# Reworked handling of the last four node blocks: early root products, block assembly in the free PSUM bank, direct count transposes, and a new engine order in the kernel's tail

A Trainium2 kernel in raw Bass, reviewed for correctness before it was run.

## The reference

~~~python
import numpy as np
import jax
import jax.numpy as jnp
def _softmax(x, axis=-1):
    return jax.nn.softmax(x, axis=axis)
def _gelu(x):
    return jax.nn.gelu(x, approximate=True)
def _silu(x):
    return jax.nn.silu(x)
def _sigmoid(x):
    return jax.nn.sigmoid(x)
def _layernorm(x, axis=-1, eps=1e-05):
    m = jnp.mean(x, axis=axis, keepdims=True)
    v = jnp.var(x, axis=axis, keepdims=True)
    return (x - m) / jnp.sqrt(v + eps)
def _scatter_add(tgt, idx, src, axis=0):
    return tgt.at[idx].add(src)
def _segment_sum(src, seg, n):
    return jax.ops.segment_sum(src, seg, n)
kernel_name = 'mk_gnn_preln_d1_gnn_r8_cac31f'
def setup_inputs(seed: int=0):
    np.random.seed(seed)
    _w = jnp.asarray
    def _rec_inputs():
        import jax
        import jax.numpy as jnp
        _gk = jax.random.key(seed)
        x = -0.0003713 + 1 * jax.random.normal(jax.random.fold_in(_gk, 1), (6250, 128), jnp.float32)
        _s = jax.random.randint(jax.random.fold_in(_gk, 2), (50000,), 0, 6250, jnp.int32)
        _d = jax.random.randint(jax.random.fold_in(_gk, 3), (50000,), 0, 6250, jnp.int32)
        _loop = jnp.arange(6250, dtype=jnp.int32)
        src = jnp.concatenate([_s, _d, _loop])
        dst = jnp.concatenate([_d, _s, _loop])
        _o = jnp.argsort(dst, stable=True)
        src = src[_o]
        dst = dst[_o]
        edge_type_8 = jax.random.randint(jax.random.fold_in(_gk, 12), (106250,), 0, 8, jnp.int32)
        return (x, src, dst, edge_type_8)
    x, src, dst, edge_type_8 = _rec_inputs()
    def _L0_gnn_setup():
        import jax, jax.numpy as jnp
        import numpy as np
        N_NODES = 12500
        N_EDGES = 75000
        DIM = 128
        NUM_RELS = 8
        key = jax.random.key(seed)
        k_x, k_ei, k_et, k_w, k_root = jax.random.split(key, 5)
        x = jax.random.normal(k_x, (N_NODES, DIM), dtype=jnp.float32)
        edge_index = jax.random.randint(k_ei, (2, N_EDGES), 0, N_NODES, dtype=jnp.int64)
        edge_type = jax.random.randint(k_et, (N_EDGES,), 0, NUM_RELS, dtype=jnp.int64)
        W = jax.random.normal(k_w, (NUM_RELS, DIM, DIM), dtype=jnp.float32) * 0.05
        W_root = jax.random.normal(k_root, (DIM, DIM), dtype=jnp.float32) * 0.05
        bias = jnp.zeros((DIM,), dtype=jnp.float32)
        return {'x': x, 'W': W, 'W_root': W_root, 'bias': bias, 'edge_index': edge_index, 'edge_type': edge_type}
    _L0_gnn_all = _L0_gnn_setup()
    _L0_gnn_in = {k: v for k, v in _L0_gnn_all.items() if k in ('W', 'W_root', 'bias')}
    del _L0_gnn_all
    return {'x': x, 'src': src, 'dst': dst, 'edge_type_8': edge_type_8, 'L0_gnn_W': _L0_gnn_in['W'], 'L0_gnn_W_root': _L0_gnn_in['W_root'], 'L0_gnn_bias': _L0_gnn_in['bias']}
def reference(x, src, dst, edge_type_8, L0_gnn_W, L0_gnn_W_root, L0_gnn_bias):
    import jax
    import jax.numpy as jnp
    def _L0_gnn_ref(x, W, W_root, bias, edge_index, edge_type):
        import jax, jax.numpy as jnp
        import numpy as np
        N_NODES = 12500
        N_EDGES = 75000
        DIM = 128
        NUM_RELS = 8
        src = edge_index[0]
        dst = edge_index[1]
        n = x.shape[0]
        num_rels = W.shape[0]
        x_j = x[src]
        out = x @ W_root + bias
        for r in range(num_rels):
            m = (edge_type == r).astype(x.dtype)
            msg = x_j @ W[r] * m[:, None]
            agg = jax.ops.segment_sum(msg, dst, num_segments=n)
            cnt = jax.ops.segment_sum(m, dst, num_segments=n)
            out = out + agg / jnp.maximum(cnt, 1.0)[:, None]
        return out
    edge_index = jnp.stack([src, dst])
    h = jnp.maximum(_layernorm(x, axis=-1), 0.0)
    x = x + _L0_gnn_ref(h, L0_gnn_W, L0_gnn_W_root, L0_gnn_bias, edge_index, edge_type_8)
    return x
_drawn_inputs = setup_inputs
def setup_inputs(seed=0):
    import zlib
    import numpy as np
    out = dict(_drawn_inputs(seed))
    spreads = {'L0_gnn_bias': (0.0, 0.1)}
    factors = {}
    for name, (base, spread) in spreads.items():
        noise = np.random.default_rng([zlib.crc32(name.encode()), seed]).standard_normal(out[name].shape)
        drawn = base * np.exp(spread * noise) if base else spread * noise
        out[name] = jnp.asarray(drawn.astype(out[name].dtype))
    for name, factor in factors.items():
        out[name] = (out[name] * factor).astype(out[name].dtype)
    return out
~~~

## The kernel before

This version passed the check below.

Parts that the change does not touch are left out, as marked.

~~~python
from contextlib import ExitStack
from math import ceil, floor, sqrt
import numpy as np
import concourse.bass as bass
from concourse import mybir
P = 128
F = 128
R = 8
N = 6250
E = 106250
WHOLE = 48
SPARE = 5
RAW = P + SPARE
TILES = WHOLE + ceil((E - WHOLE * P) / RAW)
GT = 3
GROUPS = 5
IT = GT * GROUPS
BLK = 116
ITERS = ceil(TILES / IT)
BLOCKS = ceil(N / BLK)
LAG = 2
GALL = ceil(TILES / GT)
ENDG = (ITERS - 1) * GROUPS
LASTB = range(BLOCKS - LAG - 1, BLOCKS)
ENDB = LASTB[0] - 1
ENDI = ITERS - 2
EARLY = ENDI * GROUPS
LASTN = N - (BLOCKS - 1) * BLK
LC = N // P
REST = N - P * LC
REST_CUTS = (0, REST // 16 * 16, REST)
NORM_CUTS = [0, 4] + list(range(10, 47, 6)) + [LC + 1]
NORM_STEPS = len(NORM_CUTS) - 1
LOADS = 6
CH = BLOCKS // LOADS
BLK_CUTS = (0, BLK // 16 * 16, BLK)
RING = 5
LIVE = 4
SEG = BLK * R
RC = 126
RG = RC // GT
CHUNKS = ceil(TILES / RC)
ROWS_L = TILES - (CHUNKS - 1) * RC
PAD_DST = N
PAD_TYPE = 31
EPS = 1e-5
NODES_PER_TILE = N * RAW / E
FLAT = 6.0
PLACES = 8
# ... lines 50 to 55 left out
EDGES_L = E - start_of(TILES - 1)
WINDOWS = [window(j) for j in range(GT)]
WINN = WINDOWS[-1][1]
WIN = WINN * R
OHW = max(b - a for a, b in WINDOWS) * R
SPAN = RING * BLK
TRASH = ceil(BLOCKS * SEG / P) * P
INV_STEPS = 3
ADDS = R + 1
VW = F + 4
XG = 8
AHEAD = LAG + 3
ZERO_CUTS = [0, 3200, 4800, 6400, 8000, 2 * R * (SPAN + WINN)]
ZERO_STEPS = len(ZERO_CUTS) - 1
H_STORES = 16 * (NORM_STEPS + len(REST_CUTS) - 1)
NODE_BITS = 13
NOWHERE = 1023
HOLE = float(NOWHERE << NODE_BITS)
LOOPS = 16
SLOTS = 32
ABOVE = 4096.0
LOOP_FLAG = 1024.0
PARTS = ((0, 1), (1, 2), (3, 2), (5, 2))
PART_GROUPS = [c0 * RG for c0, n in PARTS]
PART_FROM = 3
PART_ITERS = 4
STATICS = PART_FROM + PART_ITERS * (len(PARTS) - 1) + 2
CHECKS = 4 * len(PARTS) + 5
RAW_TILES = ceil(E / P)
RAW_LAST = E - (RAW_TILES - 1) * P
assert WINN == 32 and BLOCKS == ITERS and GALL * GT == TILES and GALL == ENDG + 2 and CH * LOADS == BLOCKS
assert XG * GT > IT and XG <= 2 * GROUPS and N < 1 << NODE_BITS and WHOLE >= XG * GT and RC % GT == 0 and ROWS_L % GT == 0
def rgcn(nc, x, src, dst, etype, w, w_root, bias, out):
    f32, bf16, i32 = mybir.dt.float32, mybir.dt.bfloat16, mybir.dt.int32
    ALU, ACT, AX = mybir.AluOpType, mybir.ActivationFunctionType, mybir.AxisListType
    table = nc.dram_tensor("h_table", [N, F], f32, kind="Internal").ap()
    sums = nc.dram_tensor("segment_sums", [TRASH + P, VW], f32, kind="Internal").ap()
    with ExitStack() as ctx:
        def sb(name, shape, dt=f32):
            return ctx.enter_context(nc.sbuf_tensor(name, shape, dt))
        def pb(name, shape, dt=f32):
            return ctx.enter_context(nc.psum_tensor(name, shape, dt))
        def sem(name):
            return ctx.enter_context(nc.semaphore(name))
# ... lines 100 to 148 left out
        cnt = sb("cnt", [BLK, R])
        unflag = sb("unflag", [BLK, R])
        cnt1 = sb("cnt1", [BLK, R])
        inv = sb("inv", [BLK, R])
        h_own = sb("h_own", [P, F])
        hT = sb("hT", [P, BLK])
        even = sb("even", [BLK, F])
        w_sb = sb("w_sb", [P, R, F])
        wr_sb = sb("wr_sb", [P, F])
        bias_sb = sb("bias_sb", [1, F])
        ident = sb("ident", [P, P])
        ones = sb("ones", [P, P])
        ones_bf = sb("ones_bf", [P, P], bf16)
# ... lines 162 to 198 left out
        acc = pb("acc", [P, GROUPS, 2, 256])
        fin = pb("fin", [P, 2, 512])
        zp = pb("zp", [P, 512])
        own_part = fin[:, 0, 0:R // 2 * BLK].rearrange("p (r n) -> p r n", r=R // 2)
        cntT = zp[0:BLK, P:P + R]
        ownT = zp[:, 256:256 + BLK]
        src0_in, consts_in = sem("src0_in"), sem("consts_in")
        edges_in = [sem("src_in"), sem("dst_in"), sem("type_in")]
        x_in = [sem(f"x_in{c}") for c in range(NORM_STEPS)]
        pads, ident_made, iota_made, laps_made, low_made, rows_made = (
            sem("pads"), sem("ident_made"), sem("iota_made"), sem("laps_made"), sem("low_made"), sem("rows_made"))
        eps_made, ones_made, zeros_made, ring_cleared, top_made = (
            sem("eps_made"), sem("ones_made"), sem("zeros_made"), sem("ring_cleared"), sem("top_made"))
# ... lines 212 to 231 left out
        fold_done, summed, cnt_taken, slot_clear = sem("fold_done"), sem("summed"), sem("cnt_taken"), sem("slot_clear")
        own_h, own_T, own_sb, own_part_made, blk_made = (
            sem("own_h"), sem("own_T"), sem("own_sb"), sem("own_part_made"), sem("blk_made"))
        cnt_T, cnt_sb, inv_step = sem("cnt_T"), sem("cnt_sb"), sem("inv_step")
        z_low, z_root, z_high = sem("z_low"), sem("z_root"), sem("z_high")
        term_added, y_ready, stored = sem("term_added"), sem("y_ready"), sem("stored")
        check_step, bad_ready, bad_sum, flag_ready = sem("check_step"), sem("bad_ready"), sem("bad_sum"), sem("flag_ready")
        g_zeroed, g_added, g_step, g_const = sem("g_zeroed"), sem("g_added"), sem("g_step"), sem("g_const")
        g_edges, g_padded = sem("g_edges"), sem("g_padded")
        g_idx_ready, g_gathered, g_keys, g_spread = sem("g_idx_ready"), sem("g_gathered"), sem("g_keys"), sem("g_spread")
        g_eq_ready, g_summed, g_put_ready, g_put_written = (
            sem("g_eq_ready"), sem("g_summed"), sem("g_put_ready"), sem("g_put_written"))
        g_in, g_sums_in, g_means, g_T = sem("g_in"), sem("g_sums_in"), sem("g_means"), sem("g_T")
        g_own, g_own_T, g_own_sb, g_means_sb, g_z, g_y, g_stored = (
            sem("g_own"), sem("g_own_T"), sem("g_own_sb"), sem("g_means_sb"), sem("g_z"), sem("g_y"), sem("g_stored"))
        block = ctx.enter_context(nc.Block())
        def static(i, value=0):
            return isinstance(i, int) and i == value
        def tiles_in(i, q):
# ... lines 251 to 259 left out
        def part_at(i, q, step_i, step_q):
            if not isinstance(i, int) or q != step_q:
                return None
            part, rest = divmod(i - PART_FROM - step_i, PART_ITERS)
            return part + 1 if rest == 0 and 0 <= part < len(PARTS) - 1 else None
        def terms_before(b):
            return (ADDS - 1) * b + (max(0, b - ENDB) if isinstance(b, int) else 0)
        def settled(eng):
            eng.sem_inc(passed, 1)
        def run_iterations(eng, iteration, end, before_loop=lambda: None):
            for i in range(0, STATICS):
                iteration(i)
            before_loop()
# ... lines 273 to 278 left out
        fin_flat = fin[:, :, :].rearrange("p a w -> p (a w)")
        lapsT = fin_flat[0:1, 0:GALL]
        src0T = zp[:, 0:WHOLE]
        wordsT = acc_flat[:, 1536:1536 + 2 * RC]
        loopsT = acc_flat[0:GT * SLOTS, 0:2 * RG]
        badT = acc_flat[0:1, 1024:1025]
        heads_of = ident[0:RC, 0:RC].rearrange("p (g j) -> p g j", j=GT)
        @block.sync
        def _(sp):
            def rows_of(v, t, rows, chunks, w, step=RAW):
                ap = [[step, rows], [1, w]] if chunks is None else [[step, rows], [RC * step, chunks], [1, w]]
                return bass.AP(v.tensor, start_of(t), ap)
            def chunks(a, v):
                w, done = RAW + (a == 1), edges_in[a]
                sp.dma_start(e_rows_i[0:WHOLE, a, 0, 0:w], rows_of(v, 0, WHOLE, None, w, P)).then_inc(done, 16)
                sp.dma_start(e_rows_i[WHOLE:RC, a, 0, 0:w], rows_of(v, WHOLE, RC - WHOLE, None, w)).then_inc(done, 16)
                sp.dma_start(e_rows_i[:, a, 1:CHUNKS - 1, 0:w], rows_of(v, RC, RC, CHUNKS - 2, w)).then_inc(done, 16)
                sp.dma_start(e_rows_i[0:ROWS_L - 1, a, CHUNKS - 1, 0:w],
                             rows_of(v, RC * (CHUNKS - 1), ROWS_L - 1, None, w)).then_inc(done, 16)
                sp.dma_start(e_rows_i[ROWS_L - 1:ROWS_L, a, CHUNKS - 1, 0:EDGES_L],
                             rows_of(v, TILES - 1, 1, None, EDGES_L)).then_inc(done, 16)
            x_rows = x[0:P * LC, :].rearrange("(p c) f -> p c f", c=LC)
            table_rows = table[0:P * LC, :].rearrange("(p c) f -> p c f", c=LC)
            def load_x(k):
                at = slice(NORM_CUTS[k], min(NORM_CUTS[k + 1], LC))
                sp.dma_start(x_all[:, at, :], x_rows[:, at, :]).then_inc(x_in[k], 16)
                if k == NORM_STEPS - 1:
                    for a, e in zip(REST_CUTS[:-1], REST_CUTS[1:]):
                        sp.dma_start(x_all[a:e, LC, :], x[P * LC + a:P * LC + e, :]).then_inc(x_in[k], 16)
            sp.dma_start(src0_rows_i[:, :], src[0:WHOLE * P].rearrange("(t e) -> t e", e=P)).then_inc(src0_in, 16)
            load_x(0)
# ... lines 310 to 318 left out
            for k in range(NORM_STEPS):
                at = slice(NORM_CUTS[k], min(NORM_CUTS[k + 1], LC))
                sp.wait_ge(h_ready, NORM_CUTS[k + 1])
                sp.dma_start(table_rows[:, at, :], h_all[:, at, :]).then_inc(h_stored, 16)
            for a, e in zip(REST_CUTS[:-1], REST_CUTS[1:]):
                sp.dma_start(table[P * LC + a:P * LC + e, :], h_all[a:e, LC, :]).then_inc(h_stored, 16)
            sp.dma_start(w_sb[:, :, :], w.rearrange("r k n -> k r n")).then_inc(consts_in, 16)
            sp.dma_start(wr_sb[:, :], w_root).then_inc(consts_in, 16)
            sp.dma_start(bias_sb[:, :], bias.rearrange("(a n) -> a n", a=1)).then_inc(consts_in, 16)
            sp.wait_ge(h_stored, H_STORES)
            for step, (dest, rows, done) in enumerate(((h_all, table, h_blocks_in), (x_all, x, x_blocks_in))):
                for c in range(LOADS):
# ... lines 331 to 333 left out
                    for a, e in zip(BLK_CUTS[:-1], BLK_CUTS[1:]):
                        sp.dma_start(dest[a:e, c * CH:c * CH + full, :], blocks[a:e, :, :]).then_inc(done, 16)
                sp.wait_ge(pads, 6)
                sp.dma_start(dest[0:LASTN, BLOCKS - 1, :], rows[(BLOCKS - 1) * BLK:N, :]).then_inc(done, 16)
            def store(b, n):
                sp.wait_ge(y_ready, b + 1)
                sp.dma_start(out[bass.ds(b * BLK, n), :],
                             x_all[0:n, bass.ds(b, 1), :].rearrange("p a f -> p (a f)")).then_inc(stored, 16)
            with sp.Fori(0, BLOCKS - 1) as b:
                store(b, BLK)
            store(BLOCKS - 1, LASTN)
            sp.wait_ge(stored, 16 * BLOCKS)
            sp.wait_ge(flag_ready, 1)
            general = sp.value_load(flag[0:1, 0:1], min_val=0, max_val=1)
            with sp.If(general):
                sp.dma_start(sums.rearrange("(p a) c -> p a c", p=P),
                             zeros[:, 0:VW].unsqueeze(1).to_broadcast([P, (TRASH + P) // P, VW])).then_inc(g_zeroed, 16)
                def edges(t, n, before):
                    if before is not None:
                        sp.wait_ge(g_added, before)
                    for to, v in ((g_src, src), (g_dst, dst), (g_typ, etype)):
                        sp.dma_start(to[0:n, :], v[bass.ds(t * P, n)].rearrange("(e a) -> e a", a=1)).then_inc(g_edges, 16)
                edges(0, P, None)
                with sp.Fori(1, RAW_TILES - 1) as t:
# ... lines 358 to 372 left out
                block_io(BLOCKS - 1, LASTN, 16 * (BLOCKS - 1))
                sp.wait_ge(g_stored, 16 * BLOCKS)
                settled(sp)
        @block.gpsimd
        def _(pool):
            nc.gpsimd.memset(ident[:, :], 0.0).then_inc(ident_made, 1)
            pool.wait_ge(ident_made, 1)
            nc.gpsimd.affine_select(out=ident[:, :], in_=ident[:, :], compare_op=ALU.not_equal, fill=1.0,
                                    base=0, pattern=[[-1, P]], channel_multiplier=1).then_inc(ident_made, 1)
            for a, v in ((0, 0), (1, PAD_DST), (2, PAD_TYPE)):
                nc.gpsimd.memset(e_rows_i[:, a, CHUNKS - 1, :], v).then_inc(pads, 1)
            nc.gpsimd.memset(x_all[:, LC, :], 0.0).then_inc(pads, 1)
            for nodes in (x_all, h_all):
                nc.gpsimd.memset(nodes[:, BLOCKS - 1, :], 0.0).then_inc(pads, 1)
            nc.gpsimd.iota(iota[:, :], [[1, WIN]], base=0, channel_multiplier=0,
                           allow_small_or_imprecise_dtypes=True).then_inc(iota_made, 1)
            nc.gpsimd.iota(laps_at[:, :], [[1, 1]], base=SPAN, channel_multiplier=SPAN,
                           allow_small_or_imprecise_dtypes=True).then_inc(laps_made, 1)
            nc.gpsimd.iota(row_at[:, :], [[RC, CHUNKS]], base=0, channel_multiplier=1,
                           allow_small_or_imprecise_dtypes=True).then_inc(rows_made, 1)
            nc.gpsimd.iota(low[:, :], [[BLK, ITERS], [0, GROUPS]], base=-BLK, channel_multiplier=0,
                           allow_small_or_imprecise_dtypes=True).then_inc(low_made, 1)
            nc.gpsimd.memset(zeros[:, :], 0.0).then_inc(zeros_made, 1)
            nc.gpsimd.memset(ones[:, :], 1.0).then_inc(ones_made, 1)
            nc.gpsimd.memset(ones_bf[:, :], 1.0).then_inc(ones_made, 1)
            nc.gpsimd.memset(flags_bf[:, :], LOOP_FLAG).then_inc(ones_made, 1)
            def first_gathers(i):
                for j in range(IT):
# ... lines 401 to 449 left out
        def _(act):
# ... lines 451 to 526 left out
            def slot_of(b):
                return bass.ds((b % RING) * BLK, BLK)
            def take_counts(b, slot):
                act.wait_ge(summed, b + 1)
                if not static(b):
                    act.wait_ge(cnt_T, b)
                settled(act)
                nc.scalar.activation(cnt_row[:, :, :], ring[0:1, 1, :, slot], ACT.Copy).then_inc(cnt_taken, 1)
            def counts_to_sbuf(b):
                act.wait_ge(cnt_T, b + 1)
                if not static(b):
                    act.wait_ge(inv_step, INV_STEPS * b)
                settled(act)
                nc.scalar.activation(cnt[:, :], cntT, ACT.Copy).then_inc(cnt_sb, 1)
            def clear(b, slot, a):
                if a:
                    act.wait_ge(cnt_taken, b + 1)
                    settled(act)
                    act.wait_ge(own_part_made, 2 * b + 2)
                else:
                    act.wait_ge(blk_made, 2 * b + 2)
                settled(act)
                nc.scalar.activation(ring[:, a, :, slot], zeros[:, :].rearrange("p (r n) -> p r n", r=R),
                                     ACT.Copy).then_inc(slot_clear, 1)
            def iteration(i):
                b = block_of(i, LAG)
                slot = slot_of(b) if b is not None else None
                for q in range(GROUPS):
# ... lines 555 to 575 left out
                        if q == 4:
                            counts_to_sbuf(b)
                            clear(b, slot, 1)
                            clear(b, slot, 0)
                    if part_at(i, q, 3, 2) is not None:
                        words_to_sbuf(part_at(i, q, 3, 2))
                    if part_at(i, q, 3, 4) is not None:
                        keys_to_float(part_at(i, q, 3, 4))
            def end():
                b1, b2, b3 = LASTB
                stage(EARLY - 1, GROUPS - 1, GROUPS)
                own(ENDB)
                stage(EARLY, 0, GROUPS)
                take_counts(ENDB, slot_of(ENDB))
                stage(EARLY + 1, 1, GROUPS)
                own_to_sbuf(ENDB)
                counts_to_sbuf(ENDB)
                for b in LASTB:
                    own(b)
                    own_to_sbuf(b)
                    take_counts(b, slot_of(b))
                    counts_to_sbuf(b)
            def all_sources():
                act.wait_ge(src_ready, len(PARTS))
            run_iterations(act, iteration, end, all_sources)
            act.wait_ge(flag_ready, 1)
            general = act.value_load(flag[0:1, 0:1], min_val=0, max_val=1)
            with act.If(general):
                def block_h(b, n):
# ... lines 605 to 607 left out
                    nc.scalar.activation(h_own[0:BLK, :], h_all[0:BLK, bass.ds(b, 1), :].rearrange("p a f -> p (a f)"),
                                         ACT.Copy).then_inc(g_own, 1)
                    act.wait_ge(g_own_T, b + 1)
                    nc.scalar.activation(hT[:, 0:n], zp[:, 0:n], ACT.Copy).then_inc(g_own_sb, 1)
                    act.wait_ge(g_T, b + 1)
                    settled(act)
                    for r in range(R):
                        at = (r % (R // 2)) * BLK
                        nc.scalar.activation(blk[:, r, 0:n], fin[:, r // (R // 2), at:at + n], ACT.Copy).then_inc(g_means_sb, 1)
                block_h(0, BLK)
                with act.Fori(1, BLOCKS - 1) as b:
# ... lines 619 to 621 left out
        def _(dve):
# ... lines 623 to 633 left out
            def moments(k):
                dve.wait_ge(x_in[k], 16 * (len(REST_CUTS) if k == NORM_STEPS - 1 else 1))
                for c in range(NORM_CUTS[k], NORM_CUTS[k + 1]):
                    last = nc.vector.bn_stats(stats[:, c, :], x_all[:, c, :])
                last.then_inc(stats_done, 1)
                if k:
                    scales(k - 1)
                dve.wait_ge(stats_done, k + 1)
                for c in range(NORM_CUTS[k], NORM_CUTS[k + 1]):
                    last = nc.vector.bn_aggr(mv[:, c, :], stats[:, c, :])
                last.then_inc(aggr_done, 1)
            def scales(k):
                at = slice(NORM_CUTS[k], NORM_CUTS[k + 1])
                dve.wait_ge(std_ready, k + 1)
                nc.vector.reciprocal(rstd[:, at], std[:, at]).then_inc(rstd_done, 1)
                dve.wait_ge(rstd_done, k + 1)
                nc.vector.scalar_tensor_tensor(out=nmr[:, at], in0=mv[:, at, 0], scalar=-1.0,
# ... lines 651 to 1004 left out
                        if q == 0:
                            rows_in_order()
                        if q == 1:
                            places_in_order()
                        if q == 2:
                            whole_order()
            C1 = 4 * len(PARTS)
            def row_gaps():
                checked(nc.vector.tensor_reduce(in_group[:, :], heads_of.rearrange("p g j -> p j g"), AX.X, ALU.add))
                for k, (at, than) in enumerate(((0, minus_base), (RAW - 1, minus_base))):
                    checked(nc.vector.tensor_tensor(row_gap[:, k, :], dst_of[:, :, at], than[:, :], ALU.add))
                checked(nc.vector.tensor_tensor(row_gap[:, 2, :], dst_of[:, :, RAW], dst_of[:, :, 0], ALU.subtract))
                checked(nc.vector.tensor_tensor(row_gap[:, 3, :], dst_of[:, :, P], rank_from[:, :], ALU.subtract))
# ... lines 1018 to 1039 left out
            PLACE_LIMITS = ((dev[:, :], ALU.max, LIVE * BLK - WINN + 0.5), (dev[:, :], ALU.min, -0.5),
# ... lines 1041 to 1045 left out
            def whole_order():
# ... lines 1047 to 1051 left out
                           for c, (values, op, limit) in enumerate(PLACE_LIMITS)]
                for c, e, limit, cmp in limits:
                    last = nc.vector.tensor_scalar(bad[:, c:e], ext[:, c:e], limit, None, cmp)
                checked(last)
                checks_done()
                nc.vector.tensor_reduce(bad1[:, :], bad[:, :], AX.X, ALU.max).then_inc(bad_ready, 1)
            def parts_ready():
                dve.wait_ge(key_ready, len(PARTS))
                dve.wait_ge(loop_key_ready, len(PARTS))
            def in_turn(steps):
                for step in steps:
                    step()
            def add_last_terms(b):
                x_b = x_all[0:BLK, b, :]
                dve.wait_ge(z_root, b + 1)
                nc.vector.tensor_tensor(x_b, zp[0:BLK, 0:F], x_b, ALU.add).then_inc(term_added, 1)
                dve.wait_ge(z_low, b + 1)
                dve.wait_ge(inv_step, INV_STEPS * (b + 1))
                for r in range(R):
                    z = fin[0:BLK, r // (R // 2), (r % (R // 2)) * F:(r % (R // 2) + 1) * F]
                    if r == R // 2:
                        dve.wait_ge(z_high, b + 1)
                    if r == 0:
                        dve.wait_ge(y_ready, b)
                        nc.vector.tensor_scalar(even[:, :], z, inv[:, r:r + 1], None, ALU.mult).then_inc(term_added, 1)
                    else:
                        to = x_b if r % 2 else even[:, :]
                        dve.wait_ge(term_added, terms_before(b) + r)
                        nc.vector.scalar_tensor_tensor(out=to, in0=z, scalar=inv[:, r:r + 1], in1=to,
                                                       op0=ALU.mult, op1=ALU.add).then_inc(term_added, 1)
                dve.wait_ge(term_added, terms_before(b + 1))
                nc.vector.tensor_tensor(x_b, even[:, :], x_b, ALU.add).then_inc(y_ready, 1)
            def end():
                b1, b2, b3 = LASTB
                at, at_last = places_of(ENDI), places_of(ITERS - 1, 0, GALL + 2 - (ITERS - 1) * GROUPS)
                onehots(ENDI, 0, GT, [])
                add_group(EARLY - 2, 3, at[0])
                onehots(ENDI, 1, GT, inverse_counts(ENDB - 1))
                add_group(EARLY - 1, 4, at[1])
                finish_sums(ENDB, EARLY)
                finish_sums(b1, EARLY)
                onehots(ENDI, 2, GT, add_terms(ENDB - 1, range(0, 3)))
                add_group(EARLY, 0, at[2], 2 * ENDB)
                onehots(ENDI, 3, GT, add_terms(ENDB - 1, range(3, 6)))
                make_block(ENDB)
                add_group(EARLY + 1, 1, at[3])
                in_turn(add_terms(ENDB - 1, range(6, ADDS)))
                onehots(ENDI, 4, GT, inverse_counts(ENDB))
                for q in range(2):
                    onehots(ITERS - 1, q, GT, [])
                add_last_terms(ENDB)
                add_group(EARLY + 2, 2, at[4])
                make_block(b1)
                add_group(EARLY + 3, 3, at_last[0])
                in_turn(inverse_counts(b1))
                dve.wait_ge(bad_sum, 1)
                nc.vector.tensor_scalar(flag[:, :], badT, 1.0, None, ALU.min).then_inc(flag_ready, 1)
                add_last_terms(b1)
                add_group(EARLY + 4, 4, at_last[1])
                finish_sums(b2, ENDG)
                make_block(b2)
                in_turn(inverse_counts(b2))
                add_group(ENDG, 0, at_last[2])
                add_last_terms(b2)
                add_group(ENDG + 1, 1, at_last[3])
                finish_sums(b3, GALL)
                make_block(b3)
                in_turn(inverse_counts(b3))
                add_last_terms(b3)
            run_iterations(dve, iteration, end, parts_ready)
            dve.wait_ge(flag_ready, 1)
            general = dve.value_load(flag[0:1, 0:1], min_val=0, max_val=1)
            with dve.If(general):
                def chained(ins, k):
# ... lines 1126 to 1131 left out
                TILE_STEPS = 6
                def edge_tile(t):
# ... lines 1134 to 1146 left out
                    key = g_seg[:, 0:1]
                    nc.vector.tensor_scalar(g_key[:, :], ones[:, :], key, None, ALU.mult).then_inc(g_keys, 1)
                    dve.wait_ge(g_spread, t + 1)
                    nc.vector.tensor_scalar(g_eq[:, :], fin[:, 0, 0:P], key, None, ALU.is_equal).then_inc(g_eq_ready, 1)
# ... lines 1151 to 1157 left out
                    nc.vector.scalar_tensor_tensor(out=g_put[:, :], in0=g_col[:, 1:2], scalar=g_col[:, 2:3],
                                                   in1=g_row[:, :], op0=ALU.mult, op1=ALU.add).then_inc(g_put_written, 1)
                    dve.wait_ge(g_put_written, t + 1)
                    dve.wait_ge(g_summed, t + 1)
# ... lines 1162 to 1184 left out
        def _(pe):
# ... lines 1186 to 1200 left out
            def loop_transposes(part):
# ... lines 1202 to 1204 left out
                for k in range(n):
                    for j in range(GT):
                        last = nc.tensor.matmul(loopsT[j * SLOTS:(j + 1) * SLOTS, k * RG:(k + 1) * RG],
                                                top[:, c0 + k, :], heads_of[:, :, j], start=True, stop=True,
                                                tile_position=(0, j * SLOTS))
                last.then_inc(loops_T, 1)
            word_transposes(0)
            loop_transposes(0)
# ... lines 1213 to 1216 left out
            def count_laps():
                pe.wait_ge(laps_ready, 1)
                nc.tensor.matmul(lapsT, ones[:, 0:1], laps[:, :], start=True, stop=True).then_inc(laps_T, 1)
            def sums_of(i, q, n):
                g = i * GROUPS + q
                if not static(i):
                    pe.wait_ge(group_added, g - GROUPS + 1)
                both = acc[:, q, :, :].rearrange("p a (r n) -> p a r n", r=R)
                for j in range(n):
# ... lines 1226 to 1232 left out
                    else:
                        pe.wait_ge(gathered[slot], 16 * uses_of(i))
                    nc.tensor.matmul(both[:, 0, :, a:e], hg[:, slot, :], hot.rearrange("p (r n) -> p r n", r=R),
                                     start=(j == 0), stop=(j == n - 1), skip_group_check=True)
# ... lines 1237 to 1240 left out
                nc.tensor.matmul(acc[:, q, 1, :], flags_bf[:, :], loophot[:, q, :],
                                 start=False, stop=True, skip_group_check=True).then_inc(group_summed, 1)
            def own_transpose(b):
                pe.wait_ge(own_h, b + 1)
                if not static(b):
                    pe.wait_ge(term_added, terms_before(b - 1) + 1)
                nc.tensor.transpose(ownT, h_own[0:BLK, :], ident[0:BLK, 0:BLK]).then_inc(own_T, 1)
            def count_transposes(b):
                pe.wait_ge(cnt_taken, b + 1)
                pe.wait_ge(own_sb, b + 1)
                settled(pe)
                for r in range(R):
                    last = nc.tensor.transpose(cntT[:, r:r + 1], cnt_row[:, r, :], ident[0:1, 0:1])
                last.then_inc(cnt_T, 1)
            def relations(b, r0, r1, done):
                if r0 == 0:
                    pe.wait_ge(blk_made, 2 * b + 2)
                if not static(b) and r0 == R // 2:
                    pe.wait_ge(y_ready, b)
                for r in range(r0, r1):
                    at = (r % (R // 2)) * F
                    last = nc.tensor.matmul(fin[0:BLK, r // (R // 2), at:at + F], blk[:, r, :], w_sb[:, r, :],
                                            start=True, stop=True)
                if done is not None:
                    last.then_inc(done, 1)
            def root(n, first_one):
                nc.tensor.matmul(zp[0:n, 0:F], hT[:, 0:n], wr_sb[:, :], start=first_one, stop=False)
                return nc.tensor.matmul(zp[0:n, 0:F], ones[0:1, 0:n], bias_sb[:, :], start=False, stop=True)
            def root_of(b):
                pe.wait_ge(cnt_sb, b + 1)
                root(BLK, True).then_inc(z_root, 1)
            def iteration(i):
                b, done = block_of(i, LAG), block_of(i, LAG + 1)
                for q in range(GROUPS):
                    n = tiles_in(i, q)
                    if part_at(i, q, 3, 3) is not None:
                        pe.wait_ge(words_sb, part_at(i, q, 3, 3) + 1)
                    if part_at(i, q, 4, 0) is not None:
                        pe.wait_ge(loop_key_ready, part_at(i, q, 4, 0) + 1)
                    if n:
                        sums_of(i, q, n)
                    if static(i) and q == 0:
                        count_laps()
                    if static(i, 2) and q == 0:
                        pe.wait_ge(at_ready, 1)
                        pe.wait_ge(consts_in, 48)
# ... lines 1287 to 1292 left out
                        if q == 2:
                            own_transpose(b)
                        if q == 3:
                            count_transposes(b)
                        if q == 4:
                            relations(b, 0, R // 2 - 1, None)
                    if part_at(i, q, 3, 1) is not None:
                        pe.wait_ge(group_added, i * GROUPS + q - 2)
                        word_transposes(part_at(i, q, 3, 1))
                    if part_at(i, q, 3, 3) is not None:
                        pe.wait_ge(group_added, i * GROUPS + q - 2)
                        loop_transposes(part_at(i, q, 3, 3))
            def check_sum():
                pe.wait_ge(loop_key_ready, len(PARTS))
            def end():
                b1, b2, b3 = LASTB
                sums_of(ENDI, 0, GT)
                relations(ENDB - 1, R // 2 - 1, R // 2, z_low)
                root_of(ENDB - 1)
                sums_of(ENDI, 1, GT)
                relations(ENDB - 1, R // 2, R, z_high)
                own_transpose(ENDB)
                sums_of(ENDI, 2, GT)
                count_transposes(ENDB)
                sums_of(ENDI, 3, GT)
                relations(ENDB, 0, R // 2, z_low)
                root_of(ENDB)
                sums_of(ENDI, 4, GT)
                relations(ENDB, R // 2, R, z_high)
                own_transpose(b1)
                count_transposes(b1)
                relations(b1, 0, R // 2, z_low)
                root_of(b1)
                pe.wait_ge(bad_ready, 1)
                pe.wait_ge(group_added, EARLY + 3)
                nc.tensor.matmul(badT, bad1[:, :], ones[:, 0:1], start=True, stop=True).then_inc(bad_sum, 1)
                relations(b1, R // 2, R, z_high)
                own_transpose(b2)
                count_transposes(b2)
                sums_of(ITERS - 1, 0, GT)
                relations(b2, 0, R // 2, z_low)
                root_of(b2)
                relations(b2, R // 2, R, z_high)
                own_transpose(b3)
                sums_of(ITERS - 1, 1, GT)
                count_transposes(b3)
                relations(b3, 0, R // 2, z_low)
                root_of(b3)
                relations(b3, R // 2, R, z_high)
            run_iterations(pe, iteration, end, check_sum)
            pe.wait_ge(flag_ready, 1)
            general = pe.value_load(flag[0:1, 0:1], min_val=0, max_val=1)
            with pe.If(general):
                with pe.Fori(0, RAW_TILES) as t:
                    pe.wait_ge(g_keys, t + 1)
                    nc.tensor.matmul(fin[:, 0, 0:P], g_key[:, :], ident[:, :], start=True, stop=True).then_inc(g_spread, 1)
                    pe.wait_ge(g_eq_ready, t + 1)
                    pe.wait_ge(g_gathered, 16 * (t + 1))
                    nc.tensor.matmul(fin[:, 1, 0:VW], g_eq[:, :], g_h[:, :], start=True, stop=True).then_inc(g_summed, 1)
                def block_out(b, n):
                    pe.wait_ge(g_own, b + 1)
                    nc.tensor.transpose(zp[:, 0:n], h_own[0:n, :], ident[0:n, 0:n]).then_inc(g_own_T, 1)
                    pe.wait_ge(g_means, b + 1)
                    for r in range(R):
                        at = (r % (R // 2)) * BLK
                        last = nc.tensor.transpose(fin[:, r // (R // 2), at:at + n], g_s[0:n, r, 0:F], ident[0:n, 0:n])
                    last.then_inc(g_T, 1)
                    pe.wait_ge(g_own_sb, b + 1)
                    pe.wait_ge(g_means_sb, R * (b + 1))
                    for r in range(R):
                        nc.tensor.matmul(zp[0:n, 0:F], blk[:, r, 0:n], w_sb[:, r, :], start=(r == 0), stop=False)
                    root(n, False).then_inc(g_z, 1)
                with pe.Fori(0, BLOCKS - 1) as b:
                    block_out(b, BLK)
                block_out(BLOCKS - 1, LASTN)
_INS = ["x", "src", "dst", "edge_type_8", "L0_gnn_W", "L0_gnn_W_root", "L0_gnn_bias"]
def kernel(**inputs):
# ... lines 1370 to 1373 left out
    for name in _INS:
        a = np.ascontiguousarray(inputs[name])
        arrays[f"in_{name}"] = a
        args.append(nc.dram_tensor(f"in_{name}", a.shape, mybir.dt.from_np(a.dtype), kind="ExternalInput").ap())
    out = nc.dram_tensor("out_0", (N, F), mybir.dt.float32, kind="ExternalOutput").ap()
# ... lines 1379 to 1382 left out
~~~

## The change

The change shortens the serial tail after the main loop. The transposes of h and the root-plus-bias products for blocks 50 to 53 move into static iterations 15 and 16, where they borrow PSUM bank 3, so the tail no longer needs ScalarE's `own` and `own_to_sbuf` steps. Counts are transposed straight from `ring`. The self-loop part goes to `zp` instead of `fin`, so VectorE can build a block half by half while TensorE starts on the first half. The `end()` sequences of TensorE and VectorE are reordered around this.

~~~diff
--- before.py
+++ after.py
@@ -20,10 +20,10 @@
 BLOCKS = ceil(N / BLK)
 LAG = 2
 GALL = ceil(TILES / GT)
 ENDG = (ITERS - 1) * GROUPS
-LASTB = range(BLOCKS - LAG - 1, BLOCKS)
-ENDB = LASTB[0] - 1
+TAILB = range(BLOCKS - LAG - 2, BLOCKS)
+ENDB = TAILB[0]
 ENDI = ITERS - 2
 EARLY = ENDI * GROUPS
 LASTN = N - (BLOCKS - 1) * BLK
 LC = N // P
@@ -151,8 +151,12 @@
         cnt1 = sb("cnt1", [BLK, R])
         inv = sb("inv", [BLK, R])
         h_own = sb("h_own", [P, F])
         hT = sb("hT", [P, BLK])
+        tail_hT = sb("tail_hT", [P, len(TAILB), BLK])
+        tail_unflag = sb("tail_unflag", [BLK, len(TAILB), R])
+        tail_cnt1 = sb("tail_cnt1", [BLK, len(TAILB), R])
+        tail_inv = sb("tail_inv", [BLK, len(TAILB), R])
         even = sb("even", [BLK, F])
         w_sb = sb("w_sb", [P, R, F])
         wr_sb = sb("wr_sb", [P, F])
         bias_sb = sb("bias_sb", [1, F])
@@ -201,8 +205,9 @@
         zp = pb("zp", [P, 512])
         own_part = fin[:, 0, 0:R // 2 * BLK].rearrange("p (r n) -> p r n", r=R // 2)
         cntT = zp[0:BLK, P:P + R]
         ownT = zp[:, 256:256 + BLK]
+        tail_own = zp[:, 0:R // 2 * BLK].rearrange("p (r n) -> p r n", r=R // 2)
         src0_in, consts_in = sem("src0_in"), sem("consts_in")
         edges_in = [sem("src_in"), sem("dst_in"), sem("type_in")]
         x_in = [sem(f"x_in{c}") for c in range(NORM_STEPS)]
         pads, ident_made, iota_made, laps_made, low_made, rows_made = (
@@ -234,8 +239,11 @@
             sem("own_h"), sem("own_T"), sem("own_sb"), sem("own_part_made"), sem("blk_made"))
         cnt_T, cnt_sb, inv_step = sem("cnt_T"), sem("cnt_sb"), sem("inv_step")
         z_low, z_root, z_high = sem("z_low"), sem("z_root"), sem("z_high")
         term_added, y_ready, stored = sem("term_added"), sem("y_ready"), sem("stored")
+        tail_T, tail_hT_ready, tail_root, tail_root_added, tail_cnt_T, tail_inv_step = (
+            sem("tail_T"), sem("tail_hT_ready"), sem("tail_root"), sem("tail_root_added"), sem("tail_cnt_T"),
+            sem("tail_inv_step"))
         check_step, bad_ready, bad_sum, flag_ready = sem("check_step"), sem("bad_ready"), sem("bad_sum"), sem("flag_ready")
         g_zeroed, g_added, g_step, g_const = sem("g_zeroed"), sem("g_added"), sem("g_step"), sem("g_const")
         g_edges, g_padded = sem("g_edges"), sem("g_padded")
         g_idx_ready, g_gathered, g_keys, g_spread = sem("g_idx_ready"), sem("g_gathered"), sem("g_keys"), sem("g_spread")
@@ -262,9 +270,9 @@
                 return None
             part, rest = divmod(i - PART_FROM - step_i, PART_ITERS)
             return part + 1 if rest == 0 and 0 <= part < len(PARTS) - 1 else None
         def terms_before(b):
-            return (ADDS - 1) * b + (max(0, b - ENDB) if isinstance(b, int) else 0)
+            return (ADDS - 1) * b
         def settled(eng):
             eng.sem_inc(passed, 1)
         def run_iterations(eng, iteration, end, before_loop=lambda: None):
             for i in range(0, STATICS):
@@ -281,8 +289,11 @@
         src0T = zp[:, 0:WHOLE]
         wordsT = acc_flat[:, 1536:1536 + 2 * RC]
         loopsT = acc_flat[0:GT * SLOTS, 0:2 * RG]
         badT = acc_flat[0:1, 1024:1025]
+        tailT = acc_flat[:, 1536:1536 + len(TAILB) * BLK]
+        tail_roots = acc_flat[0:BLK, 1536:1536 + len(TAILB) * F]
+        tail_cntT = [acc_flat[0:BLK, at:at + n * R].rearrange("p (b r) -> p b r", r=R) for at, n in ((2048, 2), (1536, 1), (2048, 1))]
         heads_of = ident[0:RC, 0:RC].rearrange("p (g j) -> p g j", j=GT)
         @block.sync
         def _(sp):
             def rows_of(v, t, rows, chunks, w, step=RAW):
@@ -341,11 +352,11 @@
                              x_all[0:n, bass.ds(b, 1), :].rearrange("p a f -> p (a f)")).then_inc(stored, 16)
             with sp.Fori(0, BLOCKS - 1) as b:
                 store(b, BLK)
             store(BLOCKS - 1, LASTN)
-            sp.wait_ge(stored, 16 * BLOCKS)
             sp.wait_ge(flag_ready, 1)
             general = sp.value_load(flag[0:1, 0:1], min_val=0, max_val=1)
+            sp.wait_ge(stored, 16 * BLOCKS)
             with sp.If(general):
                 sp.dma_start(sums.rearrange("(p a) c -> p a c", p=P),
                              zeros[:, 0:VW].unsqueeze(1).to_broadcast([P, (TRASH + P) // P, VW])).then_inc(g_zeroed, 16)
                 def edges(t, n, before):
@@ -578,24 +589,18 @@
                             clear(b, slot, 1)
                             clear(b, slot, 0)
                     if part_at(i, q, 3, 2) is not None:
                         words_to_sbuf(part_at(i, q, 3, 2))
+                    if static(i, STATICS - 2) and q == 2:
+                        act.wait_ge(tail_T, 1)
+                        nc.scalar.activation(tail_hT[:, :, :].rearrange("p b n -> p (b n)"), tailT,
+                                             ACT.Copy).then_inc(tail_hT_ready, 1)
                     if part_at(i, q, 3, 4) is not None:
                         keys_to_float(part_at(i, q, 3, 4))
             def end():
-                b1, b2, b3 = LASTB
                 stage(EARLY - 1, GROUPS - 1, GROUPS)
-                own(ENDB)
                 stage(EARLY, 0, GROUPS)
-                take_counts(ENDB, slot_of(ENDB))
                 stage(EARLY + 1, 1, GROUPS)
-                own_to_sbuf(ENDB)
-                counts_to_sbuf(ENDB)
-                for b in LASTB:
-                    own(b)
-                    own_to_sbuf(b)
-                    take_counts(b, slot_of(b))
-                    counts_to_sbuf(b)
             def all_sources():
                 act.wait_ge(src_ready, len(PARTS))
             run_iterations(act, iteration, end, all_sources)
             act.wait_ge(flag_ready, 1)
@@ -1007,8 +1012,9 @@
                         if q == 1:
                             places_in_order()
                         if q == 2:
                             whole_order()
+                            add_tail_roots()
             C1 = 4 * len(PARTS)
             def row_gaps():
                 checked(nc.vector.tensor_reduce(in_group[:, :], heads_of.rearrange("p g j -> p j g"), AX.X, ALU.add))
                 for k, (at, than) in enumerate(((0, minus_base), (RAW - 1, minus_base))):
@@ -1054,70 +1060,101 @@
                     last = nc.vector.tensor_scalar(bad[:, c:e], ext[:, c:e], limit, None, cmp)
                 checked(last)
                 checks_done()
                 nc.vector.tensor_reduce(bad1[:, :], bad[:, :], AX.X, ALU.max).then_inc(bad_ready, 1)
+            def add_tail_roots():
+                x_tail = x_all[0:BLK, TAILB[0]:, :].rearrange("p b f -> p (b f)")
+                dve.wait_ge(tail_root, 1)
+                nc.vector.tensor_tensor(x_tail, tail_roots, x_tail, ALU.add).then_inc(tail_root_added, 1)
             def parts_ready():
                 dve.wait_ge(key_ready, len(PARTS))
                 dve.wait_ge(loop_key_ready, len(PARTS))
             def in_turn(steps):
                 for step in steps:
                     step()
+            def make_last_block(b):
+                slot = slice((b % RING) * BLK, (b % RING) * BLK + BLK)
+                h_b = tail_hT[:, b - ENDB, :].unsqueeze(1).to_broadcast([P, R // 2, BLK])
+                dve.wait_ge(summed, b + 1)
+                dve.wait_ge(y_ready, b)
+                if b == ENDB:
+                    dve.wait_ge(tail_hT_ready, 1)
+                for half, z_done in ((0, z_low), (1, z_high)):
+                    rs = slice(half * (R // 2), (half + 1) * (R // 2))
+                    dve.wait_ge(blk_made, 2 * b + half)
+                    nc.vector.scalar_tensor_tensor(out=tail_own, in0=ring[:, 1, rs, slot], scalar=LOOP_FLAG / 2, in1=h_b,
+                                                   op0=ALU.is_ge, op1=ALU.mult).then_inc(own_part_made, 1)
+                    dve.wait_ge(z_done, b)
+                    dve.wait_ge(own_part_made, 2 * b + half + 1)
+                    nc.vector.tensor_tensor(blk[:, rs, :], ring[:, 0, rs, slot], tail_own, ALU.add).then_inc(blk_made, 1)
+            def last_inverses(k, b, n):
+                at = slice(b - ENDB, b - ENDB + n)
+                dve.wait_ge(tail_cnt_T, k + 1)
+                nc.vector.tensor_scalar(tail_unflag[:, at, :], tail_cntT[k], LOOP_FLAG / 2, 1.0 - LOOP_FLAG, ALU.is_ge,
+                                        ALU.mult).then_inc(tail_inv_step, 1)
+                dve.wait_ge(tail_inv_step, INV_STEPS * k + 1)
+                nc.vector.scalar_tensor_tensor(out=tail_cnt1[:, at, :], in0=tail_cntT[k], scalar=1.0, in1=tail_unflag[:, at, :],
+                                               op0=ALU.max, op1=ALU.add).then_inc(tail_inv_step, 1)
+                dve.wait_ge(tail_inv_step, INV_STEPS * k + 2)
+                nc.vector.reciprocal(tail_inv[:, at, :], tail_cnt1[:, at, :]).then_inc(tail_inv_step, 1)
+                dve.wait_ge(tail_inv_step, INV_STEPS * (k + 1))
             def add_last_terms(b):
                 x_b = x_all[0:BLK, b, :]
-                dve.wait_ge(z_root, b + 1)
-                nc.vector.tensor_tensor(x_b, zp[0:BLK, 0:F], x_b, ALU.add).then_inc(term_added, 1)
                 dve.wait_ge(z_low, b + 1)
-                dve.wait_ge(inv_step, INV_STEPS * (b + 1))
+                if b == ENDB:
+                    dve.wait_ge(tail_root_added, 1)
                 for r in range(R):
                     z = fin[0:BLK, r // (R // 2), (r % (R // 2)) * F:(r % (R // 2) + 1) * F]
+                    by = tail_inv[:, b - ENDB, r:r + 1]
                     if r == R // 2:
                         dve.wait_ge(z_high, b + 1)
                     if r == 0:
                         dve.wait_ge(y_ready, b)
-                        nc.vector.tensor_scalar(even[:, :], z, inv[:, r:r + 1], None, ALU.mult).then_inc(term_added, 1)
+                        nc.vector.tensor_scalar(even[:, :], z, by, None, ALU.mult).then_inc(term_added, 1)
                     else:
                         to = x_b if r % 2 else even[:, :]
-                        dve.wait_ge(term_added, terms_before(b) + r)
-                        nc.vector.scalar_tensor_tensor(out=to, in0=z, scalar=inv[:, r:r + 1], in1=to,
+                        if r > 1:
+                            dve.wait_ge(term_added, terms_before(b) + r - 1)
+                        nc.vector.scalar_tensor_tensor(out=to, in0=z, scalar=by, in1=to,
                                                        op0=ALU.mult, op1=ALU.add).then_inc(term_added, 1)
                 dve.wait_ge(term_added, terms_before(b + 1))
                 nc.vector.tensor_tensor(x_b, even[:, :], x_b, ALU.add).then_inc(y_ready, 1)
             def end():
-                b1, b2, b3 = LASTB
+                b0, b1, b2, b3 = TAILB
                 at, at_last = places_of(ENDI), places_of(ITERS - 1, 0, GALL + 2 - (ITERS - 1) * GROUPS)
-                onehots(ENDI, 0, GT, [])
+                onehots(ENDI, 0, GT, inverse_counts(b0 - 1))
                 add_group(EARLY - 2, 3, at[0])
-                onehots(ENDI, 1, GT, inverse_counts(ENDB - 1))
+                onehots(ENDI, 1, GT, add_terms(b0 - 1, range(0, 3)))
                 add_group(EARLY - 1, 4, at[1])
-                finish_sums(ENDB, EARLY)
+                finish_sums(b0, EARLY)
                 finish_sums(b1, EARLY)
-                onehots(ENDI, 2, GT, add_terms(ENDB - 1, range(0, 3)))
-                add_group(EARLY, 0, at[2], 2 * ENDB)
-                onehots(ENDI, 3, GT, add_terms(ENDB - 1, range(3, 6)))
-                make_block(ENDB)
+                in_turn(add_terms(b0 - 1, range(3, ADDS)))
+                make_last_block(b0)
+                add_group(EARLY, 0, at[2], 2 * b0)
+                onehots(ENDI, 2, GT, [])
+                last_inverses(0, b0, 2)
+                add_last_terms(b0)
+                onehots(ENDI, 3, GT, [])
+                make_last_block(b1)
                 add_group(EARLY + 1, 1, at[3])
-                in_turn(add_terms(ENDB - 1, range(6, ADDS)))
-                onehots(ENDI, 4, GT, inverse_counts(ENDB))
+                add_last_terms(b1)
+                onehots(ENDI, 4, GT, [])
+                add_group(EARLY + 2, 2, at[4])
                 for q in range(2):
                     onehots(ITERS - 1, q, GT, [])
-                add_last_terms(ENDB)
-                add_group(EARLY + 2, 2, at[4])
-                make_block(b1)
                 add_group(EARLY + 3, 3, at_last[0])
-                in_turn(inverse_counts(b1))
                 dve.wait_ge(bad_sum, 1)
                 nc.vector.tensor_scalar(flag[:, :], badT, 1.0, None, ALU.min).then_inc(flag_ready, 1)
-                add_last_terms(b1)
                 add_group(EARLY + 4, 4, at_last[1])
                 finish_sums(b2, ENDG)
-                make_block(b2)
-                in_turn(inverse_counts(b2))
+                make_last_block(b2)
                 add_group(ENDG, 0, at_last[2])
+                last_inverses(1, b2, 1)
                 add_last_terms(b2)
                 add_group(ENDG + 1, 1, at_last[3])
                 finish_sums(b3, GALL)
-                make_block(b3)
-                in_turn(inverse_counts(b3))
+                make_last_block(b3)
+                last_inverses(2, b3, 1)
                 add_last_terms(b3)
             run_iterations(dve, iteration, end, parts_ready)
             dve.wait_ge(flag_ready, 1)
             general = dve.value_load(flag[0:1, 0:1], min_val=0, max_val=1)
@@ -1252,9 +1289,9 @@
                 for r in range(R):
                     last = nc.tensor.transpose(cntT[:, r:r + 1], cnt_row[:, r, :], ident[0:1, 0:1])
                 last.then_inc(cnt_T, 1)
             def relations(b, r0, r1, done):
-                if r0 == 0:
+                if r0 == 0 and done is None:
                     pe.wait_ge(blk_made, 2 * b + 2)
                 if not static(b) and r0 == R // 2:
                     pe.wait_ge(y_ready, b)
                 for r in range(r0, r1):
@@ -1276,8 +1313,12 @@
                     if part_at(i, q, 3, 3) is not None:
                         pe.wait_ge(words_sb, part_at(i, q, 3, 3) + 1)
                     if part_at(i, q, 4, 0) is not None:
                         pe.wait_ge(loop_key_ready, part_at(i, q, 4, 0) + 1)
+                    if static(i, STATICS - 2) and q == 3:
+                        pe.wait_ge(tail_hT_ready, 1)
+                    if static(i, STATICS - 1) and q == 3:
+                        pe.wait_ge(tail_root_added, 1)
                     if n:
                         sums_of(i, q, n)
                     if static(i) and q == 0:
                         count_laps()
@@ -1295,51 +1336,68 @@
                         if q == 3:
                             count_transposes(b)
                         if q == 4:
                             relations(b, 0, R // 2 - 1, None)
+                    if static(i, STATICS - 2) and q == 1:
+                        tail_transposes()
+                    if static(i, STATICS - 1) and q == 1:
+                        tail_products()
                     if part_at(i, q, 3, 1) is not None:
                         pe.wait_ge(group_added, i * GROUPS + q - 2)
                         word_transposes(part_at(i, q, 3, 1))
                     if part_at(i, q, 3, 3) is not None:
                         pe.wait_ge(group_added, i * GROUPS + q - 2)
                         loop_transposes(part_at(i, q, 3, 3))
             def check_sum():
                 pe.wait_ge(loop_key_ready, len(PARTS))
+            def tail_transposes():
+                pe.wait_ge(group_added, (STATICS - 2) * GROUPS - 1)
+                for k, b in enumerate(TAILB):
+                    last = nc.tensor.transpose(tailT[:, k * BLK:(k + 1) * BLK], h_all[0:BLK, b, :], ident[0:BLK, 0:BLK])
+                last.then_inc(tail_T, 1)
+            def tail_products():
+                pe.wait_ge(group_added, (STATICS - 1) * GROUPS - 1)
+                for k, b in enumerate(TAILB):
+                    to = tail_roots[:, k * F:(k + 1) * F]
+                    nc.tensor.matmul(to, tail_hT[:, k, :], wr_sb[:, :], start=True, stop=False)
+                    last = nc.tensor.matmul(to, ones[0:1, 0:BLK], bias_sb[:, :], start=False, stop=True)
+                last.then_inc(tail_root, 1)
+            def tail_counts(k, b, n):
+                pe.wait_ge(summed, b + n)
+                for j in range(n):
+                    at = ((b + j) % RING) * BLK
+                    for r in range(R):
+                        last = nc.tensor.transpose(tail_cntT[k][:, j, r:r + 1], ring[0:1, 1, r, at:at + BLK], ident[0:1, 0:1])
+                last.then_inc(tail_cnt_T, 1)
+            def last_relations(b):
+                pe.wait_ge(blk_made, 2 * b + 1)
+                pe.wait_ge(y_ready, b)
+                relations(b, 0, R // 2, z_low)
+                pe.wait_ge(blk_made, 2 * b + 2)
+                relations(b, R // 2, R, z_high)
             def end():
-                b1, b2, b3 = LASTB
+                b0, b1, b2, b3 = TAILB
+                relations(b0 - 1, R // 2 - 1, R // 2, z_low)
+                root_of(b0 - 1)
+                relations(b0 - 1, R // 2, R, z_high)
                 sums_of(ENDI, 0, GT)
-                relations(ENDB - 1, R // 2 - 1, R // 2, z_low)
-                root_of(ENDB - 1)
+                tail_counts(0, b0, 2)
+                last_relations(b0)
                 sums_of(ENDI, 1, GT)
-                relations(ENDB - 1, R // 2, R, z_high)
-                own_transpose(ENDB)
                 sums_of(ENDI, 2, GT)
-                count_transposes(ENDB)
+                last_relations(b1)
                 sums_of(ENDI, 3, GT)
-                relations(ENDB, 0, R // 2, z_low)
-                root_of(ENDB)
+                pe.wait_ge(tail_inv_step, 2)
                 sums_of(ENDI, 4, GT)
-                relations(ENDB, R // 2, R, z_high)
-                own_transpose(b1)
-                count_transposes(b1)
-                relations(b1, 0, R // 2, z_low)
-                root_of(b1)
                 pe.wait_ge(bad_ready, 1)
                 pe.wait_ge(group_added, EARLY + 3)
                 nc.tensor.matmul(badT, bad1[:, :], ones[:, 0:1], start=True, stop=True).then_inc(bad_sum, 1)
-                relations(b1, R // 2, R, z_high)
-                own_transpose(b2)
-                count_transposes(b2)
                 sums_of(ITERS - 1, 0, GT)
-                relations(b2, 0, R // 2, z_low)
-                root_of(b2)
-                relations(b2, R // 2, R, z_high)
-                own_transpose(b3)
+                tail_counts(1, b2, 1)
+                last_relations(b2)
                 sums_of(ITERS - 1, 1, GT)
-                count_transposes(b3)
-                relations(b3, 0, R // 2, z_low)
-                root_of(b3)
-                relations(b3, R // 2, R, z_high)
+                tail_counts(2, b3, 1)
+                last_relations(b3)
             run_iterations(pe, iteration, end, check_sum)
             pe.wait_ge(flag_ready, 1)
             general = pe.value_load(flag[0:1, 0:1], min_val=0, max_val=1)
             with pe.If(general):
~~~

## The check

The check is the build for the chip, then a run in the instruction-level simulator with its race detector on. The run must end, and the outputs must be finite and agree with the reference within bounds. The ways it can end:

A. it passes
B. a data race: two accesses to the same memory (SBUF, PSUM or DRAM) that nothing orders, a PSUM bank conflict among them
C. a semaphore race: a wait that different increments can meet, or an increment or clear that is not ordered with a wait and can change what the wait sees
D. deadlock or hang: instructions wait on each other for ever, whether the build finds the cycle, the simulator stops, or the run times out
E. NaN or inf turns up in an output or on the way
F. wrong values: finite, but they differ from the reference by more than the check allows
G. a read of memory that was never written or still holds another tile's data, or an access out of bounds
H. the build refuses the kernel: no space, an operand or instruction that the hardware rules do not allow, or a check of the builder such as low-precision accumulation
I. the chip stops the program with an error

## The review, before the run

Constants: TILES=801, ITERS=BLOCKS=54, GALL=267, ENDI=52, EARLY=260, STATICS=17, TAILB=50..53. ENDB stays 50.

**Bank 3, iteration 15.** `tail_transposes` writes columns 1536..1999.
- It waits for `group_added` 74, so group 73 (iteration 14, q=3), the bank's previous user, has been read.
- ScalarE copies after `tail_T`, and TensorE waits for `tail_hT_ready` before `sums_of(15, 3)`.
- Among the iterations, `wordsT` shares the bank only in 6, 10 and 14; its other use, `word_transposes(0)`, comes before iteration 0.
- ScalarE at (15,2) needs TensorE at (15,1), which needs VectorE's `add_group(73)` at (15,0). There is no cycle.

**Bank 3, iteration 16.** `tail_products` fills 4×128=512 columns, exactly one bank.
- It waits for `group_added` 79, which covers group 78.
- Its groups run start to stop one after another, so a later `start=True` clears only bits of finished groups.
- VectorE adds at (16,2), and TensorE waits for `tail_root_added` before `sums_of(16, 3)`.
- This needs the hidden branch around `whole_order()` to be iteration 16. At iteration 15 it would deadlock. STATICS leaves iteration 16 free after the last part, which fits.

**Load ordering.** TensorE now reads `h_all` directly, and VectorE reads `x_all` blocks 50..53 early. The waits on `h_blocks_in` and `x_blocks_in` are not shown. Each is one semaphore over 13 DMAs, so only a wait for the total is usable, and it must precede block 0. TensorE inherits the `h_all` ordering through `own_h`. `consts_in` 48 is waited on at iteration 2.

**Count transposes.**
- k=0 writes bank 4 after `summed` 52, which follows `add_group(259)`. `pe.wait_ge(tail_inv_step, 2)` then covers both VectorE reads before `sums_of(52, 4)`.
- k=1 writes bank 3 after `summed` 53, so 265 groups have been added. k=2 writes bank 4 after `summed` 54.
- `ring` slots 0..3 are not written concurrently. Group 260 starts near node 6088 in block 52, and group 265 near 6205 in block 53. The old `take_counts` had the same overlap in time.

**`zp`.** The last TensorE write is `root_of(49)`. VectorE waited for `z_root` and then `y_ready` 50 before writing `tail_own`. ScalarE's reads are ordered through `own_sb` and `cnt_sb`. `tail_own` has 464 columns and only VectorE uses it. The next half waits for `blk_made` before rewriting it.

**`blk` and `fin`.**
- Each half of `blk` is overwritten after `z_low` or `z_high` reaches b.
- TensorE reads half 0 at `blk_made` 2b+1 and half 1 at 2b+2.
- `last_relations` waits for `y_ready` b before reusing `fin`. The later overlap is bank 0 reads against bank 1 writes.

**Counts.** `term_added` is now eight per tail block, matching `terms_before(b) = 8b`. The wait `+ r - 1` covers term r-2, the last writer of the same accumulator, and the final sum waits for all eight. `own_part_made` and `blk_made` remain two per block. `tail_inv_step` is 3 per k.

**End order.** TensorE's block 49 relations need only `y_ready` 49 and `cnt_sb` 50 from iteration 51. `sums_of(52, 0)` precedes `add_group(260)`. `last_relations(50)` needs block data that VectorE makes before it waits for group 260. `badT` needs `group_added` 263, and `add_group(262)` comes earlier on VectorE. ScalarE's remaining stages appear to need `group_summed` only up to 262. No visible wait remains on a dropped `own_h`, `cnt_sb` or `cnt_T` value for blocks 50 and up.

**Operands and numerics.** Each VectorE instruction has at most one PSUM tensor input, PSUM outputs are fp32, and all operands start at partition 0. The summation order does not change. The count correction is max(c,1)−1023 when flagged, which is correct. New SBUF is about 2.2 KB per partition.

**SyncE.** Loading `flag` before the `stored` wait is harmless. The wait still stands before the `If`.

Least trusted: bank 3 borrowed in iterations 15 and 16, because it rests on hidden placement and load waits.

A 0.75, B 0.06, C 0.02, D 0.06, E 0.01, F 0.04, G 0.02, H 0.03, I 0.01

Forecast: A

## The result

The version passed the check. It also gave the right result on a Trainium2 chip.

## Why

The version passed the simulator with its race detector on, and gave the right result on a chip. No variant with a line left out was run, so each "slip" below is reasoned from the code and marked not run.

**Bank 3 on loan, iterations 15 and 16.** `tailT` covers columns 1536..1999 and `tail_roots` covers 1536..2047, all inside `acc` bank 3.
- `tail_transposes` waits for `group_added` 15·5−1 = 74, so group 73, the bank's last user, has been read.
- The bank's next group is 78. Its own wait in `sums_of` is `g - GROUPS + 1`, also 74, so it does not protect the loan.
- `pe.wait_ge(tail_hT_ready, 1)` before that group does protect it. Without it no visible wait would keep TensorE from overwriting `tailT` during ScalarE's copy (not run).
- Iteration 16 repeats the pattern with 79 and `tail_root_added`.
- Written-bits left in the bank do no harm. The next group's `start=(j == 0)` matmul writes all 128 partitions, and the PSUM page of the Trainium skill says such a matmul clears the whole bank's bits in the quadrants it writes.

**Bank 4 for the counts of blocks 50 and 51.** `tail_counts(0, b0, 2)` waits for `summed` 52, which VectorE gives after `add_group(EARLY - 1, 4, at[1])`, group 259. Group 264 uses the bank next, and its wait for `group_added` 260 is already met by then. `pe.wait_ge(tail_inv_step, 2)` orders it: the two VectorE instructions that read the counts from PSUM give the first two increments. The order also follows from `pe.wait_ge(y_ready, b)` in `last_relations(b1)`, which stands earlier on TensorE: VectorE gives `y_ready` 51 in `add_last_terms(b0)`, after `last_inverses(0, b0, 2)` has waited for all three of its steps. On the visible code the explicit wait is thus a second guard, and the reads would be ordered without it (not run). Later counts use banks 3 and 4 after their last groups, 263 and 264, have been added.

**Half-block assembly.** TensorE may multiply half 0 of a block into `fin[:, 0]` while VectorE builds half 1. The self-loop part therefore had to leave `fin[:, 0]`, where `own_part` lies, and `tail_own` in `zp` does that. Had it stayed, VectorE and TensorE could have met in one bank (not run). The last TensorE write of `zp` before the `If(general)` path is `root_of(b0 - 1)`, and `dve.wait_ge(y_ready, b)` comes after its sum was taken.

**Counts of increments.** The root term left `add_last_terms`, so a tail block now gives 8 `term_added`, and `terms_before(b)` became `(ADDS - 1) * b`. With the old formula the final wait for block 50 would ask for 409 when 8·51 = 408 had been made. The next increment stands behind that wait in VectorE's own code, so it would hang (not run). The wait `terms_before(b) + r - 1` covers term r−2, the last writer of the same accumulator.

**Order in `end()`.**
- On TensorE, `last_relations(b0)` stands before `sums_of(ENDI, 1, GT)`. On VectorE, `make_last_block(b0)` stands before `add_group(EARLY + 1, 1, at[3])`. VectorE's wait for group 261 thus comes after it has made the data that TensorE needs to get there.
- On TensorE, the `badT` matmul stands after `sums_of(ENDI, 4, GT)`. On VectorE, `onehots(ENDI, 4, GT, [])` and `add_group(EARLY + 2, 2, at[4])` both stand before the wait on `bad_sum`.

**Not settled.** The bodies of `onehots`, `add_group`, `finish_sums` and `stage`, the waits on `h_blocks_in` and `x_blocks_in`, and the trip on which `add_tail_roots` runs stand in lines left out. The passing run shows that they fit together, not by which line. No timing is printed, so the gain is unknown.

## On a chip

The PSUM page of the Trainium skill says that two engines on one bank and quadrant at once raise an error and can give wrong data, and a simulator pass alone does not show what the chip does. The reported right result on a Trainium2 chip answers it for that run; how much faster the new tail is rests on nothing shown.

## The review in hindsight

The forecast was right. The step that carried it was finding, for each borrowed bank, a wait that orders the borrower's last reader before the next group: "`pe.wait_ge(tail_inv_step, 2)` then covers both VectorE reads before `sums_of(52, 4)`", and the matching `tail_hT_ready` and `tail_root_added` pairs for bank 3. It did not work out the wait that each next group already had, nor note that `y_ready` 51 in `last_relations(b1)` already gives the bank 4 order. Recounting `term_added` as eight per tail block against `terms_before(b) = 8b` ruled out one possible hang.

One gap is real. The review checked `start=True` only inside `tail_products`. It did not ask what written-bits the transposes and products leave in bank 3 for the next group, whose last matmul into `acc[:, q, 1, :]` has `start=False`. The visible `start=(j == 0)` answers it, and earlier groups leave bits in that half in any case.

The least-trusted place was fairly chosen: the trip on which `add_tail_roots` runs could not be read from the visible code, and the review said so and named the deadlock that the wrong trip would cause.

## What to carry to other kernels

When a change borrows a PSUM bank between two of its regular uses, work out in numbers the wait that the next regular user already has; if it was met before the loan began, look for another wait, a new one or one already earlier on that engine's path, that orders the borrower's last reader before that use. When a term moves out of a counted sequence, recount the increments per block and every formula built on them. When two engines are to overlap on halves of one buffer, check that no scratch of the one lies in a PSUM bank the other now touches, and lay both engines' new orders side by side to see that each wait's producer comes earlier.
